# A change to a kernel

A Trainium2 kernel in Tile for eight cores. Each change is traced through the code before it is run; then its result is given, and at the end why.

## The inputs

From the reference program:

~~~python
kernel_name = 'mk_xattn_ffn_d1_seqx_r4_ef2cb3'
~~~

The reference program's inputs, by name, type and shape, before any split over the cores:

~~~text
x: bfloat16 [16, 256, 512]
fside_S2_0: bfloat16 [256]
ctx_2048: bfloat16 [16, 256, 512]
L0_xattn_k: bfloat16 [32, 512]
L0_ffn_gate_w: bfloat16 [64, 512]
L0_ffn_gate_up_proj: bfloat16 [64, 512, 384]
L0_ffn_down_proj: bfloat16 [64, 192, 512]
L0_ffn_shared_gate_w: bfloat16 [384, 512]
L0_ffn_shared_up_w: bfloat16 [384, 512]
L0_ffn_shared_down_w: bfloat16 [512, 384]
~~~

## The kernel

This version passes the check below. Parts that the changes do not touch are left out, as marked.

~~~python
import concourse.bass as bass
from concourse import mybir
from concourse.libnrt import PhysicalAddress, get_dma_mask_from_physical, logical_to_physical_core_id
from concourse.masks import make_identity
F16 = mybir.dt.float16
BF = mybir.dt.bfloat16
F32 = mybir.dt.float32
I32 = mybir.dt.int32
U32 = mybir.dt.uint32
ALU = mybir.AluOpType
ACT = mybir.ActivationFunctionType
AX = mybir.AxisListType
MESH = ("core_a", "core_b", "hbm")
NB, NH, NI, L, P = 16, 4, 8, 512, 128
NL = 11
NE = NB - NL
PL, PE_ = 8 * NL, 16 * NE
W = 520
EPS = 1e-5
def input_shard_spec():
    return {
        "x": (None, MESH, None),
        "ctx_2048": (None, MESH, None),
        "fside_S2_0": (MESH,),
        "L0_xattn_k": (MESH, None),
        "L0_ffn_gate_up_proj": (MESH, None, None),
        "L0_ffn_down_proj": (MESH, None, None),
    }
def kernel(tc, ins, outs):
# ... lines 30 to 33 left out
    gw_d = ins["L0_ffn_gate_w"]
    gu_d, dn_d = ins["L0_ffn_gate_up_proj"], ins["L0_ffn_down_proj"]
    sg_d, su_d, sd_d = ins["L0_ffn_shared_gate_w"], ins["L0_ffn_shared_up_w"], ins["L0_ffn_shared_down_w"]
    kp = nc.dram_tensor("kpad", [NH, 640], BF)
    agd = nc.dram_tensor("agd", [8, NH, P, L], F16)
    snd = nc.dram_tensor("snd", [2048 + 1024, W], BF)
    x2d = nc.dram_tensor("x2d", [NH * P, L], BF)
    dense = nc.dram_tensor("dense", [4096 + 1024, L], BF)
    from contextlib import ExitStack
    def rev(ap):
        return ap[:, ::-1]
    with ExitStack() as es:
        cst = es.enter_context(tc.sbuf_pool(name="cst", bufs=1))
        wk = es.enter_context(tc.sbuf_pool(name="wk", bufs=2))
        ps = es.enter_context(tc.psum_pool(name="ps", bufs=1))
        st1 = es.enter_context(ExitStack())
        yp = st1.enter_context(tc.sbuf_pool(name="yp", bufs=1))
        def pst(shape, dt, tag, bufs):
            return ps.tile(shape, dt, name=tag, tag=tag, bufs=bufs)
        zk = cst.tile([NH, 128], BF, name="zk")
        nc.vector.memset(zk[:], 0.0)
        wz = cst.tile([P, L], F16, name="wz")
        nc.vector.memset(wz[:], 0.0)
        x_sb = cst.tile([P, NH, L], BF, name="x_sb", tag="rc0")
        c_sb = cst.tile([P, NH, L], BF, name="c_sb", tag="rc1")
        T = cst.tile([P, NH, L], BF, name="T", tag="rc2")
        kap = kp[:, :]
        skb = cst.tile([P, 32], BF, name="skb")
        gw = yp.tile([64, L], BF, name="gw")
        sgw = yp.tile([P, 3, L], BF, name="sgw")
        suw = yp.tile([P, 3, L], BF, name="suw")
        sdw = cst.tile([P, 4, 384], BF, name="sdw")
        wgA = [cst.tile([P, 4, 4, 2, P], BF, name="wgA%d" % q) for q in range(2)]
        wgB = [cst.tile([P, 4, 4, 2, 64], BF, name="wgB%d" % q) for q in range(2)]
        wdn = cst.tile([P, 8, 2, L], BF, name="wdn")
        zt = yp.tile([P, 4, W], BF, name="zt")
        def load_xc(h):
            nc.sync.dma_start(out=x_sb[:, h, :], in_=x_d[:, h * NI:(h + 1) * NI, :].rearrange("b i l -> i b l"))
            nc.sync.dma_start(out=c_sb[:, h, :], in_=c_d[:, h * NI:(h + 1) * NI, :].rearrange("b i l -> i b l"))
        with tc.manual_schedule(engines={mybir.EngineType.SP, mybir.EngineType.Activation}):
            nc.scalar.dma_start(out=kp[:, 128:640], in_=k_d[:, :])
            warm = cst.tile([NH, 1], F32, name="warm")
            nc.scalar.activation(out=warm[:], in_=zk[:, 0:1], func=ACT.Exp)
            nc.sync.dma_start(out=x_sb[:, 0, :], in_=x_d[:, 0:NI, :].rearrange("b i l -> i b l"))
            nc.scalar.dma_start(out=kp[:, 0:128], in_=zk[:])
            nc.sync.dma_start(out=c_sb[:, 0, :], in_=c_d[:, 0:NI, :].rearrange("b i l -> i b l"))
            nc.sync.dma_start(out=skb[:], in_=sk_d[:].unsqueeze(0).to_broadcast([P, 32]))
            for h in range(NH):
                (nc.sync if h else nc.scalar).dma_start(out=T[:, h, :], in_=bass.AP(kap.tensor, 1 + 640 * h, [[1, P], [1, L]]))
                if h + 1 < NH:
                    load_xc(h + 1)
            nc.sync.dma_start(out=gw[:], in_=gw_d[:, :])
            nc.sync.dma_start(out=sgw[:], in_=sg_d[:, :].rearrange("(a p) f -> p a f", p=P))
            nc.sync.dma_start(out=suw[:], in_=su_d[:, :].rearrange("(a p) f -> p a f", p=P))
            nc.sync.dma_start(out=sdw[:], in_=sd_d[:, :].rearrange("(a p) f -> p a f", p=P))
            for e in range(8):
                gue = gu_d[e].rearrange("(p a) (k c) -> p (a k) c", a=4, k=2)
                nc.sync.dma_start(out=wgA[e // 4][:, e % 4].rearrange("p a k c -> p (a k) c"), in_=gue[:, :, 0:P])
                nc.sync.dma_start(out=wgB[e // 4][:, e % 4].rearrange("p a k c -> p (a k) c"), in_=gue[:, :, P:192])
            nc.sync.dma_start(out=wdn[:, :, 0, :], in_=dn_d[:, 0:P, :].rearrange("e p l -> p e l"))
            nc.sync.dma_start(out=wdn[64:P, :, 1, :], in_=dn_d[:, P:192, :].rearrange("e p l -> p e l"))
        idh = cst.tile([P, P], F16, name="idh")
        idb = cst.tile([P, P], BF, name="idb")
        E = cst.tile([P, NB], F16, name="E")
        Sel = cst.tile([P, 8 * 144], F16, name="Sel")
        Mi = cst.tile([P, NI], F32, name="Mi")
        skm = cst.tile([P, NH, NI], F32, name="skm")
        skp = cst.tile([P, NH], F32, name="skp")
        Bo = cst.tile([P, NH, P], F16, name="Bo")
        U = cst.tile([P, P], F16, name="U")
        Ui = cst.tile([P, P], F16, name="Ui")
        io_t = cst.tile([P, 32], F32, name="io_t")
        io_p = cst.tile([P, 1], F32, name="io_p")
        io_1 = cst.tile([P, P, 4], BF, name="io_1")
        th = cst.tile([P, 4], F32, name="th")
        io_e = cst.tile([P, P, 8], F16, name="io_e")
        dump = cst.tile([P, 8], F32, name="dump")
        pi = cst.tile([P, 1], I32, name="pi")
        pr = cst.tile([P, 2], I32, name="pr")
        prf = cst.tile([P, 2], F32, name="prf")
        E8 = cst.tile([P, 8], F32, name="E8")
        R8 = cst.tile([P, P], F16, name="R8")
        rs2 = cst.tile([P, 4, 8], F16, name="rs2")
        rst = cst.tile([P, 8, 32], F16, name="rst")
        RH = cst.tile([P, 8, 68], F16, name="RH")
        mhalf = cst.tile([P, 1], F32, name="mhalf")
        ones = cst.tile([P, 1], F32, name="ones")
        gwT = cst.tile([P, 4, 64], BF, name="gwT")
        eb = cst.tile([P, 8, W], BF, name="eb")
        xe = cst.tile([PE_, 2, L], BF, name="xe")
        xq = cst.tile([PL, 4, L], BF, name="xq")
        fe = cst.tile([PE_, 2, L], BF, name="fe")
        falle = cst.tile([PE_, 2, 8, L], BF, name="falle")
        def keep_warm(n):
            hot = pst([P, L], F32, "sm", 1)
            for _ in range(n):
                nc.tensor.matmul(hot[:], lhsT=wz[:, 0:P], rhs=wz[:], start=True, stop=True)
        def const_0():
            nc.gpsimd.memset(mhalf[:], -0.5)
            nc.gpsimd.memset(ones[:], 1.0)
            nc.gpsimd.memset(idh[:], 0.0)
            nc.gpsimd.affine_select(out=idh[:], in_=idh[:], pattern=[[-1, P]], compare_op=ALU.not_equal, fill=1.0, base=0, channel_multiplier=1)
            nc.vector.memset(Sel[:], 0.0)
        def const_1():
            with nc.allow_low_precision(reason="0/1 entries"):
                nc.vector.tensor_reduce(out=E[:], in_=idh[:].rearrange("p (i b) -> p b i", b=NB), axis=AX.X, op=ALU.add)
            nc.vector.tensor_copy(Sel[:].rearrange("p (j x) -> p j x", x=144)[:, :, 0:NB], E[:].unsqueeze(1).to_broadcast([P, NI, NB]))
            nc.vector.tensor_copy(idb[:], idh[:])
        def const_2():
            nc.vector.tensor_reduce(out=Mi[:], in_=idh[:].rearrange("p (i b) -> p i b", b=NB), axis=AX.X, op=ALU.add)
            nc.vector.tensor_tensor(out=skm[:], in0=skb[:].rearrange("p (h i) -> p h i", i=NI), in1=Mi[:].unsqueeze(1).to_broadcast([P, NH, NI]), op=ALU.mult)
            nc.vector.tensor_reduce(out=skp[:], in_=skm[:], axis=AX.X, op=ALU.add)
        def const_Bo(h):
            nc.gpsimd.tensor_scalar(out=Bo[:, h, :].rearrange("p (j b) -> p j b", b=NB), in0=E[:].unsqueeze(1).to_broadcast([P, NI, NB]), scalar1=skp[:, h:h + 1], scalar2=None, op0=ALU.mult)
        def const_3():
            tg = pst([P, 4, 64], BF, "sm", 1)
            for f in range(4):
                nc.tensor.transpose(tg[:, f, :], gw[:, f * P:(f + 1) * P], idb[0:64, 0:64])
            nc.scalar.copy(gwT[:], tg[:])
        def const_4():
            nc.gpsimd.memset(zt[:], 0.0)
            nc.gpsimd.memset(eb[:, :, L:W], 0.0)
            for q in range(4):
                nc.sync.dma_start(out=snd[q * 512:(q + 1) * 512, :].rearrange("(p a) f -> p a f", a=4), in_=zt[:])
        def const_5():
            nc.gpsimd.memset(U[:], 1.0)
            nc.gpsimd.affine_select(out=U[:], in_=U[:], pattern=[[1, P]], compare_op=ALU.is_gt, fill=0.0, base=0, channel_multiplier=-1)
            nc.gpsimd.memset(Ui[:], 1.0)
            nc.gpsimd.affine_select(out=Ui[:], in_=Ui[:], pattern=[[1, P]], compare_op=ALU.is_ge, fill=0.0, base=0, channel_multiplier=-1)
            nc.gpsimd.iota(io_e[:], pattern=[[1, P], [0, 8]], base=0, channel_multiplier=0, allow_small_or_imprecise_dtypes=True)
            nc.gpsimd.iota(io_t[:], pattern=[[1, 32]], base=0, channel_multiplier=0, allow_small_or_imprecise_dtypes=True)
            nc.gpsimd.iota(io_p[:], pattern=[[1, 1]], base=0, channel_multiplier=1, allow_small_or_imprecise_dtypes=True)
            nc.gpsimd.iota(th[:], pattern=[[1, 4]], base=0, channel_multiplier=0, allow_small_or_imprecise_dtypes=True)
            nc.gpsimd.iota(io_1[:], pattern=[[1, P], [0, 4]], base=1, channel_multiplier=0, allow_small_or_imprecise_dtypes=True)
            nc.gpsimd.iota(dump[:], pattern=[[128, 8]], base=2048, channel_multiplier=1, allow_small_or_imprecise_dtypes=True)
            nc.gpsimd.iota(pi[:], pattern=[[1, 1]], base=0, channel_multiplier=1)
        def const_6():
            nc.gpsimd.memset(rs2[:], 1.0)
            nc.gpsimd.memset(rs2[:, :, 0:1], 0.0)
            nc.gpsimd.memset(rst[:], 1.0)
            nc.gpsimd.memset(rst[:, :, 0:1], 0.0)
            nc.gpsimd.memset(RH[:, :, 35:36], 1.0)
            nc.vector.tensor_scalar(out=pr[:, 0:1], in0=pi[:], scalar1=7, scalar2=9, op0=ALU.bitwise_and, op1=ALU.logical_shift_left)
            nc.vector.tensor_scalar(out=pr[:, 1:2], in0=pi[:], scalar1=3, scalar2=None, op0=ALU.logical_shift_right)
            nc.vector.tensor_reduce(out=E8[:], in_=idh[:].rearrange("p (b r) -> p r b", r=8), axis=AX.X, op=ALU.add)
            nc.vector.tensor_tensor(out=R8[:].rearrange("p (b r) -> p b r", r=8), in0=U[:].rearrange("p (b r) -> p b r", r=8), in1=E8[:].unsqueeze(1).to_broadcast([P, 16, 8]), op=ALU.mult)
            nc.vector.tensor_copy(prf[:], pr[:])
            nc.vector.tensor_copy(RH[:, :, 33:35], prf[:].unsqueeze(1).to_broadcast([P, 8, 2]))
        WT_g = cst.tile([P, 4, 384], BF, name="WT_g")
        WT_u = cst.tile([P, 4, 384], BF, name="WT_u")
        WT_d = cst.tile([P, 3, L], BF, name="WT_d")
        def weight_T(blocks):
            t = pst([P, 8, P], BF, "y", 2)
            q = 0
            for src, dst, n, a in blocks:
                for f in range(n):
                    nc.tensor.transpose(t[:, q + f, :], src[:, a, f * P:(f + 1) * P], idb[:])
                q += n
            q = 0
            for src, dst, n, a in blocks:
                nc.scalar.copy(dst[:, :, a * P:(a + 1) * P], t[:, q:q + n, :])
                q += n
        xnT = cst.tile([P, 4, NH, P], F16, name="xnT", tag="rc3")
        x2b = yp.tile([P, NH, L], BF, name="x2b")
        S = cst.tile([64, NB, NH, NI], BF, name="S")
        RT = cst.tile([P, 8, 32], BF, name="RT")
        rs_x = cst.tile([P, NH], F32, name="rs_x")
        mv_x = cst.tile([P, NH, 2], F32, name="mv_x")
        hq = cst.tile([P, 3, 4, PL], F16, name="hq")
        he = cst.tile([P, 3, 2, PE_], F16, name="he")
        vs, crs, ws, vcT, css, accs, xns, lgs, mxs, nms, exs, sms, rss, mvs, wts = ({} for _ in range(15))
        kvs, ys, yes, ycs = {}, {}, {}, {}
        def stats_x(h):
            st = wk.tile([P, 6], F32, name="stx")
            nc.vector.bn_stats(out=st[:], in_=x_sb[:, h, :])
            nc.vector.bn_aggr(out=mv_x[:, h, :], in_=st[:])
            nc.vector.tensor_scalar(out=rs_x[:, h:h + 1], in0=mv_x[:, h, 1:2], scalar1=EPS, scalar2=None, op0=ALU.add)
            nc.gpsimd.tensor_tensor(out=rs_x[:, h:h + 1], in0=rs_x[:, h:h + 1], in1=mhalf[:], op=ALU.pow)
        def prep(h):
            crs[h] = wk.tile([P, L], F16, name="cr")
            nc.gpsimd.tensor_copy(crs[h][:], c_sb[:, h, ::-1])
            vs[h] = wk.tile([P, L], F16, name="v")
            nc.vector.tensor_scalar(out=vs[h][:], in0=x_sb[:, h, ::-1], scalar1=mv_x[:, h, 0:1], scalar2=rs_x[:, h:h + 1], op0=ALU.subtract, op1=ALU.mult)
        def prep_w(h):
            ws[h] = wk.tile([P, L], F16, name="w_")
            nc.gpsimd.tensor_tensor(out=ws[h][:], in0=vs[h][:], in1=crs[h][:], op=ALU.mult)
        def prep_T(h):
            t = pst([P, 8, P], F16, "tp", 1)
            for m in range(4):
                nc.tensor.transpose(t[:, m, :], vs[h][:, (3 - m) * P:(4 - m) * P], idh[:])
            for m in range(4):
                nc.tensor.transpose(t[:, 4 + m, :], crs[h][:, (3 - m) * P:(4 - m) * P], idh[:])
            vcT[h] = wk.tile([P, 8, P], F16, name="vcT")
            nc.scalar.copy(vcT[h][:], t[:])
        def kv(s):
            h, g = divmod(s, 4)
            kvs[s] = yp.tile([P, 4, 2, P], F16, name="KV", bufs=4)
            for jj in range(2):
                j = g * 2 + jj
                va = vcT[h][:, 0:4, :].rearrange("p m (i b) -> p m i b", b=NB)
                ca = vcT[h][:, 4:8, j * 16:(j + 1) * 16].unsqueeze(2).to_broadcast([P, 4, NI, NB])
                nc.vector.tensor_tensor(out=kvs[s][:, :, jj, :].rearrange("p m (i b) -> p m i b", b=NB), in0=va, in1=ca, op=ALU.mult)
        def Y(s):
            h, g = divmod(s, 4)
            y = ys[s] = pst([P, 2, L], F32, "y", 2)
            for jj in range(2):
                for m in range(4):
                    nc.tensor.matmul(y[:, jj, m * P:], lhsT=kvs[s][:, m, jj, :], rhs=T[:, h, 0:L - m * P], start=(m == 0), stop=(m == 3), skip_group_check=True)
        def YE(s):
            yes[s] = yp.tile([P, 2, L], F16, name="ye", bufs=3)
            nc.scalar.copy(yes[s][:], ys[s][:])
        def YC(s):
            h, g = divmod(s, 4)
            ycs[s] = yp.tile([P, 2, L], F16, name="yc", bufs=3)
            nc.vector.tensor_tensor(out=ycs[s][:], in0=yes[s][:], in1=c_sb[:, h, :].unsqueeze(1).to_broadcast([P, 2, L]), op=ALU.mult)
        def SL(s):
            h, g = divmod(s, 4)
            if g == 0:
                accs[h] = pst([P, L], F32, "acc", 2)
                nc.tensor.matmul(accs[h][:], lhsT=idb[:], rhs=x_sb[:, h, :], start=True, stop=False)
            if g == 3:
                nc.tensor.matmul(accs[h][:], lhsT=idh[:], rhs=css[h][:], start=False, stop=False)
            for jj in range(2):
                j = g * 2 + jj
                nc.tensor.matmul(accs[h][:], lhsT=Sel[:, j * P:(j + 1) * P], rhs=ycs[s][:, jj, :], start=False, stop=(j == 7))
        def SP(h):
            sp_ = pst([P, L], F32, "sm", 1)
            nc.tensor.matmul(sp_[:], lhsT=Bo[:, h, :], rhs=ws[h][:], start=True, stop=True)
            lgs["sp"] = sp_
        def CS(h):
            css[h] = wk.tile([P, L], F16, name="cs")
            nc.vector.tensor_tensor(out=css[h][:], in0=lgs["sp"][:, ::-1], in1=c_sb[:, h, :], op=ALU.mult)
        def ln_a(h):
            st = wk.tile([P, 6], F32, name="bst")
            mvs[h] = wk.tile([P, 2], F32, name="bmv")
            rss[h] = wk.tile([P, 1], F32, name="brs")
            nc.vector.bn_stats(out=st[:], in_=accs[h][:])
            nc.vector.bn_aggr(out=mvs[h][:], in_=st[:])
            nc.vector.tensor_scalar(out=rss[h][:], in0=mvs[h][:, 1:2], scalar1=EPS, scalar2=None, op0=ALU.add)
            nc.gpsimd.tensor_tensor(out=rss[h][:], in0=rss[h][:], in1=mhalf[:], op=ALU.pow)
        n_ag = [0]
        def ln_b(h, cc):
            nb = wk.tile([P, 1], F32, name="nb")
            nc.vector.scalar_tensor_tensor(out=nb[:], in0=mvs[h][:, 0:1], scalar=-1.0, in1=rss[h][:], op0=ALU.mult, op1=ALU.mult)
            xns[h] = wk.tile([P, L], F16, name="xn")
            nc.scalar.activation(out=xns[h][:], in_=accs[h][:], func=ACT.Identity, bias=nb[:], scale=rss[h][:])
            n_ag[0] += cc.remote_dma_broadcast_einops(agd[:, h, :, :], xns[h][:], remote_sem=sem_ag, repeat="R p l -> S R p l")
            nc.scalar.copy(x2b[:, h, :], accs[h][:])
            nc.sync.dma_start(out=x2d[h * P:(h + 1) * P, :], in_=x2b[:, h, :])
        def g_T(h):
            t3 = pst([P, 4, P], F16, "tp", 1)
            for m in range(4):
                nc.tensor.transpose(t3[:, m, :], xns[h][:, m * P:(m + 1) * P], idh[:])
            nc.scalar.copy(xnT[:, :, h, :], t3[:])
        def g_lg(h):
            lg = lgs[h] = pst([P, 64], F32, "sm", 1)
            for f in range(4):
                nc.tensor.matmul(lg[:], lhsT=xnT[:, f, h, :], rhs=gwT[:, f, :], start=(f == 0), stop=(f == 3))
            mxs[h] = wk.tile([P, 8], F32, name="mx")
            nc.vector.max(out=mxs[h][:], in_=lg[:])
            nms[h] = wk.tile([P, 1], F32, name="nm")
            nc.vector.tensor_scalar(out=nms[h][:], in0=mxs[h][:, 0:1], scalar1=-1.0, scalar2=None, op0=ALU.mult)
        def g_ex(h):
            exs[h] = wk.tile([P, 64], F32, name="ex")
            sms[h] = wk.tile([P, 1], F32, name="smx")
            nc.scalar.activation(out=exs[h][:], in_=lgs[h][:], func=ACT.Exp, bias=nms[h][:], scale=1.0, accum_out=sms[h][:])
        def g_wt(h):
            rc = wk.tile([P, 1], F32, name="rc")
            nc.vector.reciprocal(rc[:], sms[h][:])
            nc.vector.tensor_scalar(out=exs[h][:], in0=exs[h][:], scalar1=rc[:], scalar2=1e-30, op0=ALU.mult, op1=ALU.max)
            wts[h] = wk.tile([P, 64], BF, name="wt")
            nc.vector.scalar_tensor_tensor(out=wts[h][:], in0=lgs[h][:], scalar=mxs[h][:, 5:6], in1=exs[h][:], op0=ALU.is_ge, op1=ALU.mult)
        def g_S(h):
            t4 = pst([64, P], BF, "sm", 1)
            nc.tensor.transpose(t4[:], wts[h][:], idb[:])
            nc.vector.tensor_copy(S[:, :, h, :].rearrange("e b j -> e j b"), t4[:].rearrange("e (j b) -> e j b", b=NB))
        def sh_mm(dst, W, a, lo, hi):
            for f in range(4):
                nc.tensor.matmul(dst[:, lo:hi], lhsT=W[:, f, a * P:(a + 1) * P], rhs=xnT[:, f].rearrange("p h t -> p (h t)")[:, lo:hi], start=(f == 0), stop=(f == 3))
        with tc.collective(replica_groups=G8, shared_outs=[agd[:], RT[:]], sems=2) as cc:
            sem_ag, sem_rt = cc.sems
            with tc.manual_schedule(engines={mybir.EngineType.PE, mybir.EngineType.DVE, mybir.EngineType.Activation, mybir.EngineType.Pool}):
# ... lines 316 to 327 left out
                for s in range(16):
# ... lines 329 to 360 left out
                    elif g == 2:
# ... lines 362 to 371 left out
                        if h >= 2:
                            g_S(h - 2)
                    else:
                        YC(s - 1)
                        if s + 2 < 16:
# ... lines 377 to 394 left out
                g_wt(2)
                weight_T([(suw, WT_u, 4, 0), (suw, WT_u, 4, 1)])
                g_S(2)
                ln_b(3, cc)
                gu_p = pst([P, 2, L], F32, "y", 2)
                sh_mm(gu_p[:, 0, :], WT_g, 0, 0, 384)
                g_T(3)
                sh_mm(gu_p[:, 1, :], WT_u, 0, 0, 256)
                g_lg(3)
                g_ex(3)
                g_wt(3)
                weight_T([(sgw, WT_g, 4, 2), (suw, WT_u, 4, 2)])
                g_S(3)
            for w in range(2):
                nc.sync.dma_start(out=xe[:, w, :], in_=x2d[:, :].rearrange("(w t b) l -> w t b l", w=2, b=NB)[w][:, NL:NB])
            for q in range(4):
                nc.sync.dma_start(out=xq[:, q, :], in_=x2d[:, :].rearrange("(m q b) l -> q m b l", q=4, b=NB)[q][:, 0:NL])
            n_rt = cc.remote_dma_broadcast_einops(RT[:], S[:].rearrange("e b h j -> e b (h j)"), remote_sem=sem_rt,
                                                  rearrange="R (S a) b t -> S (b R) a t")
            cc.wait_inc(sem_rt, n_rt, acquire=[RT[:]])
            cc.wait_inc(sem_ag, n_ag[0], acquire=[agd[:]])
        M = cst.tile([P, 8, 32], F16, name="M")
        C = cst.tile([P, 8, 32], F16, name="C")
        ge = cst.tile([P, 2, P, 8], F16, name="ge")
        be = cst.tile([P, 2, 8], F16, name="be")
        RHn = cst.tile([P, 8, 68], F16, name="RHn")
        Gs = cst.tile([P, 8, 4], F32, name="Gs")
        r0 = cst.tile([P, 8], F32, name="r0")
        cm = cst.tile([P, 8, 32], F32, name="cm")
        eq = cst.tile([P, 8, 32], F32, name="eq")
        u_ = cst.tile([P, 8], F32, name="u_")
        row = cst.tile([P, 8], F32, name="row")
        gi = cst.tile([P, 8], I32, name="gi")
        sr = cst.tile([P, 8], F32, name="sr")
        si = cst.tile([P, 8], I32, name="si")
        ww = cst.tile([P, 8], F32, name="ww")
        gx = cst.tile([P, 8, L], F16, name="gx")
        K = cst.tile([P, 8, 32], F16, name="K")
        cnt = cst.tile([P, 4, 8], F16, name="cnt")
        ci = cst.tile([P, 4, 8], F16, name="ci")
        RB = cst.tile([P, 2, 8, 4], F16, name="RB")
        bf_ = cst.tile([P, 8, 32], F16, name="bf_")
        D4 = cst.tile([P, 8, 4], F32, name="D4")
        uq = cst.tile([P, 8], F32, name="uq")
        bd = cst.tile([P, 8, 31], F16, name="bd")
        ui = cst.tile([P, 8], I32, name="ui")
        Bs = cst.tile([P, 8, 4], F32, name="Bs")
        g4 = cst.tile([P, 8, 4], F32, name="g4")
        hp_ = cst.tile([P, 8], F32, name="hp_")
        cv = cst.tile([P, 8], F32, name="cv")
        pos = cst.tile([P, 8], F32, name="pos")
        okv = cst.tile([P, 8], F32, name="okv")
        ov = cst.tile([P, 8], BF, name="ov")
        ovs = cst.tile([P, 8, 8], BF, name="ovs")
        ovn = cst.tile([P, 1], F32, name="ovn")
        ovi = cst.tile([1, 1], I32, name="ovi")
        giu, siu = gi[:].bitcast(U32), si[:].bitcast(U32)
        agf = agd[:].rearrange("r h p l -> (r h p) l")
        HV = (slice(0, 4), slice(4, 8))
        def early(ap):
            return ap.rearrange("p (m q b) -> p m q b", q=4, b=NB)[:, :, :, 0:NL]
        def late(ap):
            return ap.rearrange("p (t b) -> p t b", b=NB)[:, :, NL:NB]
        def by_q(ap):
            return ap.rearrange("p q (m b) -> p m q b", b=NL)
        def by_w(ap):
            return ap.rearrange("p w (t b) -> p (w t) b", b=NE)
        def sh_act(a, gu_p):
            sg = wk.tile([P, 512], F16, name="sg")
            nc.scalar.activation(out=sg[:], in_=gu_p[:, 0, :], func=ACT.Silu)
            nc.vector.tensor_tensor(out=by_q(hq[:, a]), in0=early(gu_p[:, 1, :]), in1=early(sg[:]), op=ALU.mult)
            nc.vector.tensor_tensor(out=by_w(he[:, a]), in0=late(gu_p[:, 1, :]), in1=late(sg[:]), op=ALU.mult)
        with tc.manual_schedule(engines={mybir.EngineType.PE, mybir.EngineType.DVE, mybir.EngineType.Activation, mybir.EngineType.Pool}):
            sh_mm(gu_p[:, 0, :], WT_g, 0, 384, 512)
            sh_mm(gu_p[:, 1, :], WT_u, 0, 256, 512)
            nc.vector.tensor_scalar(out=M[:], in0=RT[:], scalar1=0.0, scalar2=None, op0=ALU.is_gt)
            nc.vector.tensor_tensor_scan(out=C[:].rearrange("p e t -> p (e t)"), data0=rst[:].rearrange("p e t -> p (e t)"), data1=M[:].rearrange("p e t -> p (e t)"), initial=0.0, op0=ALU.mult, op1=ALU.add)
            sh_act(0, gu_p)
            nc.scalar.copy(RH[:, :, 36:68], RT[:])
            nc.scalar.copy(RH[:, :, 0:32], C[:])
            gu1 = pst([P, 2, L], F32, "y", 2)
            sh_mm(gu1[:, 0, :], WT_g, 1, 0, 512)
            sh_mm(gu1[:, 1, :], WT_u, 1, 0, 512)
            bp = pst([P, 2, 8], F32, "sm", 1)
            nc.tensor.matmul(bp[:, 0, :], lhsT=U[:], rhs=C[:, :, 31], start=True, stop=True)
            nc.tensor.matmul(bp[:, 1, :], lhsT=Ui[:], rhs=C[:, :, 31], start=True, stop=True)
            nc.vector.tensor_scalar(out=be[:], in0=bp[:], scalar1=255.0, scalar2=None, op0=ALU.min)
            nc.vector.tensor_copy(RH[:, :, 32], be[:, 0, :])
            nc.scalar.mul(RHn[:], RH[:], -1.0)
            for w in range(2):
                nc.vector.tensor_tensor(out=ge[:, w], in0=io_e[:], in1=be[:, w, :].unsqueeze(1).to_broadcast([P, P, 8]), op=ALU.is_ge)
            gu2 = pst([P, 2, L], F32, "y", 2)
            sh_mm(gu2[:, 0, :], WT_g, 2, 0, 512)
            sh_act(1, gu1)
            Gp = []
# ... lines 490 to 495 left out
            def each(f):
                for q in range(2):
                    f(q, HV[q])
# ... lines 499 to 521 left out
            def bucket_1():
                nc.vector.tensor_tensor(out=K[:], in0=C[:], in1=be[:, 0, :].unsqueeze(2).to_broadcast([P, 8, 32]), op=ALU.add)
                nc.vector.scalar_tensor_tensor(out=K[:], in0=K[:], scalar=128.0, in1=M[:], op0=ALU.is_le, op1=ALU.mult)
                with nc.allow_low_precision(reason="counts up to 8"):
                    nc.vector.tensor_reduce(out=cnt[:].rearrange("p q e -> p e q"), in_=K[:].rearrange("p e (m q) -> p e q m", q=4), axis=AX.X, op=ALU.add)
                nc.vector.tensor_tensor_scan(out=ci[:].rearrange("p q e -> p (q e)"), data0=rs2[:].rearrange("p q e -> p (q e)"), data1=cnt[:].rearrange("p q e -> p (q e)"), initial=0.0, op0=ALU.mult, op1=ALU.add)
            def bucket_2():
                rp = pst([P, NH], F32, "acc", 2)
                nc.tensor.matmul(rp[:], lhsT=R8[:], rhs=ci[:, :, 7], start=True, stop=True)
                nc.vector.tensor_tensor(out=ci[:], in0=ci[:], in1=cnt[:], op=ALU.subtract)
                nc.vector.tensor_tensor(out=RB[:, 0], in0=ci[:].rearrange("p q e -> p e q"), in1=rp[:].unsqueeze(1).to_broadcast([P, 8, NH]), op=ALU.add)
                nc.vector.tensor_scalar(out=RB[:, 1], in0=RB[:, 0], scalar1=-1.0, scalar2=None, op0=ALU.mult)
            def bucket_3():
                Bp = pst([P, 8, NH], F32, "acc", 2)
                for e in range(8):
                    for w in range(2):
                        nc.tensor.matmul(Bp[:, e, :], lhsT=ge[:, w, :, e], rhs=RB[:, w, e, :], start=(w == 0), stop=(w == 1))
                nc.vector.tensor_tensor(out=bd[:], in0=bf_[:, :, 1:32], in1=bf_[:, :, 0:31], op=ALU.subtract)
                nc.vector.tensor_tensor(out=bf_[:, :, 1:32], in0=bd[:], in1=cm[:, :, 1:32], op=ALU.mult)
                nc.vector.tensor_tensor(out=bf_[:, :, 0], in0=bf_[:, :, 0], in1=cm[:, :, 0], op=ALU.mult)
                nc.vector.tensor_copy(ui[:], u_[:])
                nc.vector.tensor_scalar(out=ui[:], in0=ui[:], scalar1=3, scalar2=None, op0=ALU.bitwise_and)
                nc.vector.tensor_copy(uq[:], ui[:])
                nc.vector.tensor_reduce(out=D4[:], in_=bf_[:].rearrange("p e (m q) -> p e q m", q=4), axis=AX.X, op=ALU.add)
                nc.vector.tensor_tensor(out=g4[:], in0=uq[:].unsqueeze(2).to_broadcast([P, 8, NH]), in1=th[:].unsqueeze(1).to_broadcast([P, 8, NH]), op=ALU.is_equal)
                nc.vector.tensor_tensor(out=row[:], in0=row[:], in1=Gs[:, :, 2], op=ALU.add)
                nc.vector.tensor_tensor(out=D4[:], in0=Bp[:], in1=D4[:], op=ALU.add)
            def bucket_4():
                nc.vector.tensor_tensor(out=cv[:], in0=u_[:], in1=uq[:], op=ALU.subtract)
                nc.vector.tensor_tensor(out=Bs[:], in0=D4[:], in1=g4[:], op=ALU.mult)
                nc.vector.scalar_tensor_tensor(out=cv[:], in0=cv[:], scalar=NL / 4.0, in1=Gs[:, :, 2], op0=ALU.mult, op1=ALU.add)
                nc.vector.tensor_reduce(out=pos[:], in_=Bs[:], axis=AX.X, op=ALU.add)
                nc.vector.tensor_scalar(out=eb[:, :, L], in0=cv[:], scalar1=1.0, scalar2=None, op0=ALU.add)
                nc.vector.scalar_tensor_tensor(out=hp_[:], in0=Gs[:, :, 2], scalar=NL - 0.5, in1=Gs[:, :, 3], op0=ALU.is_le, op1=ALU.mult)
                nc.vector.scalar_tensor_tensor(out=okv[:], in0=pos[:], scalar=63.5, in1=hp_[:], op0=ALU.is_le, op1=ALU.mult)
                nc.vector.scalar_tensor_tensor(out=sr[:], in0=Gs[:, :, 1], scalar=0.125, in1=pos[:], op0=ALU.mult, op1=ALU.add)
                nc.vector.scalar_tensor_tensor(out=sr[:], in0=uq[:], scalar=512.0, in1=sr[:], op0=ALU.mult, op1=ALU.add)
                nc.vector.tensor_tensor(out=sr[:], in0=sr[:], in1=dump[:], op=ALU.subtract)
                nc.vector.tensor_tensor(out=sr[:], in0=sr[:], in1=okv[:], op=ALU.mult)
                nc.vector.tensor_tensor(out=si[:], in0=sr[:], in1=dump[:], op=ALU.add)
                nc.vector.tensor_tensor(out=ov[:], in0=Gs[:, :, 3], in1=okv[:], op=ALU.subtract)
            gxTs, gys, hds, scat = {}, {}, {}, []
            sls = [cst.tile([P, 2, P], F16, name="sl%d" % q) for q in range(2)]
            for q in range(2):
                nc.gpsimd.memset(sls[q][:], 0.0)
            def x_T(e):
                t = pst([P, 4, P], F16, "sm" if e % 2 else "tp", 1)
                for f in range(4):
                    nc.tensor.transpose(t[:, f, :], gx[:, e, :].rearrange("s (p a) -> s a p", a=4)[:, f, :], idh[:])
                gxTs[e] = wk.tile([P, 4, P], F16, name="gxT")
                nc.vector.tensor_copy(gxTs[e][:], t[:])
            def x_gu(e):
                gy = pst([P, 2, L], F32, "y", 2)
                gu = gy[:, 0, 0:384].rearrange("p (a t) -> p a t", a=3)
                for a in range(3):
                    for f in range(4):
                        w = wgA[e // 4][:, e % 4, f, a, :] if a < 2 else wgB[e // 4][:, e % 4, f].rearrange("p k c -> p (k c)")
                        nc.tensor.matmul(gu[:, a, :], lhsT=w, rhs=gxTs[e][:, f, :], start=(f == 0), stop=(f == 3))
                sl = sls[e % 2]
                nc.scalar.activation(out=sl[:, 0, :], in_=gu[:, 0, :], func=ACT.Silu)
                nc.scalar.activation(out=sl[64:P, 1, :], in_=gu[0:64, 2, :], func=ACT.Silu)
                hds[e] = wk.tile([P, 2, P], F16, name="hd")
                nc.vector.tensor_tensor(out=hds[e][:], in0=gu[:, 1:3, :], in1=sl[:], op=ALU.mult)
            def x_dn(e):
                eo = pst([P, L], F32, "acc", 2)
                nc.tensor.matmul(eo[:], lhsT=hds[e][:, 0, :], rhs=wdn[:, e, 0, :], start=True, stop=False)
                nc.tensor.matmul(eo[:], lhsT=hds[e][64:P, 1, :], rhs=wdn[64:P, e, 1, :], start=False, stop=True)
                nc.scalar.activation(out=eb[:, e, 0:L], in_=eo[:], func=ACT.Copy, scale=ww[:, e:e + 1])
                d = nc.gpsimd.indirect_dma_start(out=snd[:, :], out_offset=bass.IndirectOffsetOnAxis(ap=siu[:, e:e + 1], axis=0),
                                                 in_=eb[:, e, :], in_offset=None)
                for p in scat:
                    tc.declare_no_dep(d.ins, p.ins, reason="the rows of two experts' slots differ")
                scat.append(d)
            bucket_1()
            bucket_2()
            x_T(0)
        st1.close()
        fl = es.enter_context(tc.sbuf_pool(name="fl", bufs=1))
        falls = [fl.tile([PL, 8, L], BF, name="fall%d" % q) for q in range(4)]
        rcv = [cst.tile([P, 4, W], BF, name="rcv%d" % q, tag="rc%d" % q) for q in range(4)]
        fin = cst.tile([P, NH, L], BF, name="fin")
        with tc.collective(replica_groups=G8, shared_outs=[r[:] for r in rcv] + [ovs[:], falle[:]] + [f[:] for f in falls], sems=10) as cc:
            with tc.manual_schedule(engines={mybir.EngineType.PE, mybir.EngineType.DVE, mybir.EngineType.Activation, mybir.EngineType.Pool, mybir.EngineType.SP}):
                for e in range(8):
                    if e + 1 < 8:
                        x_T(e + 1)
                    x_gu(e)
                    if e == 0:
                        bucket_3()
                        n1 = cc.remote_dma_broadcast_einops(falle[:], fe[:], remote_sem=cc.sems[4], repeat="R p w l -> S p w R l")
                        cc.wait_inc(cc.sems[4], n1, acquire=[falle[:]])
                    if e == 1:
                        bucket_4()
                        n1 = cc.remote_dma_broadcast_einops(ovs[:], ov[:], remote_sem=cc.sems[5], repeat="R p e -> S p R e")
                        cc.wait_inc(cc.sems[5], n1, acquire=[ovs[:]])
                    if e == 4:
                        for w in range(2):
                            nc.sync.dma_start(out=out[:, :, :].rearrange("b (r w t) l -> w t b r l", w=2, t=16)[w][:, NL:NB], in_=falle[:, w])
                    if e >= 1:
                        x_dn(e - 1)
                x_dn(7)
                for q in range(4):
                    n1 = cc.remote_dma_broadcast_einops(rcv[q][:], snd[q * 512:(q + 1) * 512, :], remote_sem=cc.sems[q], rearrange="R (S a k) n -> S (k R) a n", sizes={"a": 4})
                    for p in scat:
                        tc.add_manual_dep(cc.last_trigger.ins, p.ins.name, mybir.DependencyInfo(mybir.DependencyClass.Sync, mybir.DependencyReason.DATA), reason="every expert's rows")
                    cc.wait_inc(cc.sems[q], n1, acquire=[rcv[q][:]])
                os_ = []
                for q in range(4):
                    o = pst([PL, L], F32, "acc" if q < 2 else "y", 2)
                    os_.append(o)
                    for a in range(3):
                        nc.tensor.matmul(o[:], lhsT=hq[:, a, q, :], rhs=WT_d[:, a, :], start=(a == 0), stop=False)
                    nc.tensor.matmul(o[:], lhsT=idb[0:PL, 0:PL], rhs=xq[:, q, :], start=False, stop=False)
                keep_warm(8)
                for q in range(4):
                    cl = wk.tile([P, 4], BF, name="cl")
                    nc.vector.tensor_copy(cl[:], rcv[q][:, :, L])
                    oh = wk.tile([P, PL, 4], BF, name="oh")
                    nc.vector.tensor_tensor(out=oh[:], in0=io_1[:, 0:PL], in1=cl[:].unsqueeze(1).to_broadcast([P, PL, 4]), op=ALU.is_equal)
                    for a in range(4):
                        nc.tensor.matmul(os_[q][:], lhsT=oh[:, :, a], rhs=rcv[q][:, a, 0:L], start=False, stop=(a == 3))
                    nc.scalar.copy(fin[0:PL, q, :], os_[q][:])
                nc.vector.tensor_reduce(out=ovn[:], in_=ovs[:].rearrange("p r e -> p (r e)"), axis=AX.X, op=ALU.add)
                on_ = pst([1, 1], F32, "sm", 1)
                nc.tensor.matmul(on_[:], lhsT=ovn[:], rhs=ones[:], start=True, stop=True)
                nc.vector.tensor_copy(ovi[:], on_[:])
            for arm in tc.SwitchCoreId([mybir.EngineType.Pool, mybir.EngineType.SP], n=512):
                rank = arm.logical % 8
                phys = [logical_to_physical_core_id(arm.logical - rank + r, arm.node_id_4, trn_type="TRN2") for r in range(8)]
                pa = PhysicalAddress.from_phys(phys[0], node_id=arm.node_id_4)
                total = sum(bin(get_dma_mask_from_physical(p, phys[0])).count("1") for p in phys[1:])
                for q in range(4):
                    if rank == 0:
                        nc.gpsimd.tensor_copy(falls[q][:, 0], fin[0:PL, q])
                        cc.wait_inc(cc.sems[6 + q], total, acquire=[falls[q][:]])
                        nc.sync.dma_start(out=out[:, :, :].rearrange("b (r m q) l -> q m b r l", m=8, q=4)[q][:, 0:NL], in_=falls[q][:])
                    else:
                        cc.remote_dma(falls[q][:, rank], fin[0:PL, q], remote_sem=cc.sems[6 + q], pid=pa.pnc, routing_id=pa.rid,
                                      dma_engine_mask=get_dma_mask_from_physical(arm.pa.phys, phys[0]))
        full = nc.values_load(ovi[:], min_val=0, max_val=65536)
        with tc.If(full > 0):
            fs, fi = cst.tile([P, 8], F32, name="fs"), cst.tile([P, 8], I32, name="fi")
            rout = cst.tile([P, NH, L], BF, name="rout", tag="gx")
            x2r = cst.tile([P, NH, L], BF, name="x2r", tag="rc0")
            zr = cst.tile([P, 4, L], BF, name="zr", tag="rc1")
            fallf = [cst.tile([P, 8, L], BF, name="fallf%d" % h, tag=("wgA0", "wgA1", "wgB0", "wgB1")[h]) for h in range(NH)]
            nc.sync.dma_start(out=x2r[:], in_=x2d[:, :].rearrange("(h p) l -> p h l", p=P))
            nc.vector.memset(zr[:], 0.0)
            for q in range(8):
                nc.sync.dma_start(out=dense[q * 512:(q + 1) * 512, :].rearrange("(p a) f -> p a f", a=4), in_=zr[:])
            nc.vector.tensor_scalar(out=dump[:], in0=dump[:], scalar1=2048.0, scalar2=None, op0=ALU.add)
            nc.vector.tensor_tensor(out=fs[:], in0=row[:], in1=dump[:], op=ALU.subtract)
            nc.vector.tensor_tensor(out=fs[:], in0=fs[:], in1=Gs[:, :, 3], op=ALU.mult)
            nc.vector.tensor_tensor(out=fi[:], in0=fs[:], in1=dump[:], op=ALU.add)
            fiu = fi[:].bitcast(U32)
            for e in range(8):
                nc.gpsimd.indirect_dma_start(out=dense[:, :], out_offset=bass.IndirectOffsetOnAxis(ap=fiu[:, e:e + 1], axis=0),
                                             in_=eb[:, e, 0:L], in_offset=None, compute_op=ALU.add)
            with tc.collective(replica_groups=G8, shared_outs=[rout[:]], shared_ins=[dense[:]], sems=1) as cc:
                n1 = cc.remote_dma_broadcast_einops(rout[:], dense[0:4096, :], remote_sem=cc.sems[0], reduce="R (S h p) n -> S p h n", op=ALU.add, sizes={"h": NH})
                cc.wait_inc(cc.sems[0], n1, acquire=[rout[:]], acquire_for_writing=[dense[:]])
            hid = cst.tile([P, 3, NH * P], F16, name="hid", tag="rc3")
            for a in range(3):
                nc.vector.tensor_copy(early(hid[:, a, :]), by_q(hq[:, a]))
                nc.vector.tensor_copy(late(hid[:, a, :]), by_w(he[:, a]))
            for h in range(NH):
                o = pst([P, L], F32, "acc", 2)
# ... lines 689 to 691 left out
                nc.vector.tensor_tensor(out=fin[:, h, :], in0=o[:], in1=rout[:, h, :], op=ALU.add)
            with tc.collective(replica_groups=G8, shared_outs=[f[:] for f in fallf], sems=1) as cc:
                n1 = sum(cc.remote_dma_broadcast_einops(fallf[h][:], fin[:, h], remote_sem=cc.sems[0], repeat="R p l -> S p R l") for h in range(NH))
                cc.wait_inc(cc.sems[0], n1, acquire=[f[:] for f in fallf])
            for h in range(NH):
                nc.sync.dma_start(out=out[:, :, :].rearrange("b (r h j) l -> h j b r l", j=NI, h=NH)[h], in_=fallf[h][:])
~~~

## The check

Each version is built for the chip and then run in the instruction-level simulator with its race detector on. The run must end, and the outputs must be finite and agree with the reference within bounds. A version can fail by a data race, a semaphore race, a deadlock, NaN or inf, wrong values, a read of memory that it has not written, or a refusal by the build. The simulator fills memory that was never written with NaN and refuses most reads of bytes that still belong to an earlier tile. Tile gives a tile its slot at its first write; tiles of one tag take their slots in the order in which the code first writes them, while other ready work may be reordered; a deadlock over slots is found when the kernel is built.

## Change 1, to the kernel above

~~~diff
--- before.py
+++ after.py
@@ -63,8 +63,8 @@
         sgw = yp.tile([P, 3, L], BF, name="sgw")
         suw = yp.tile([P, 3, L], BF, name="suw")
         sdw = cst.tile([P, 4, 384], BF, name="sdw")
-        wgA = [cst.tile([P, 4, 4, 2, P], BF, name="wgA%d" % q) for q in range(2)]
-        wgB = [cst.tile([P, 4, 4, 2, 64], BF, name="wgB%d" % q) for q in range(2)]
+        wgu = [cst.tile([P, 2, 4, 2, 192], BF, name="wgu%d" % q, tag="big%d" % q) for q in range(4)]
+        sls = [cst.tile([P, 2, P], F16, name="sl%d" % q) for q in range(2)]
         wdn = cst.tile([P, 8, 2, L], BF, name="wdn")
         zt = yp.tile([P, 4, W], BF, name="zt")
         def load_xc(h):
@@ -87,9 +87,7 @@
             nc.sync.dma_start(out=suw[:], in_=su_d[:, :].rearrange("(a p) f -> p a f", p=P))
             nc.sync.dma_start(out=sdw[:], in_=sd_d[:, :].rearrange("(a p) f -> p a f", p=P))
             for e in range(8):
-                gue = gu_d[e].rearrange("(p a) (k c) -> p (a k) c", a=4, k=2)
-                nc.sync.dma_start(out=wgA[e // 4][:, e % 4].rearrange("p a k c -> p (a k) c"), in_=gue[:, :, 0:P])
-                nc.sync.dma_start(out=wgB[e // 4][:, e % 4].rearrange("p a k c -> p (a k) c"), in_=gue[:, :, P:192])
+                nc.sync.dma_start(out=wgu[e // 2][:, e % 2].rearrange("p a k c -> p (a k c)"), in_=gu_d[e].rearrange("(p a) f -> p (a f)", a=4))
             nc.sync.dma_start(out=wdn[:, :, 0, :], in_=dn_d[:, 0:P, :].rearrange("e p l -> p e l"))
             nc.sync.dma_start(out=wdn[64:P, :, 1, :], in_=dn_d[:, P:192, :].rearrange("e p l -> p e l"))
         idh = cst.tile([P, P], F16, name="idh")
@@ -210,12 +208,12 @@
             nc.vector.tensor_scalar(out=rs_x[:, h:h + 1], in0=mv_x[:, h, 1:2], scalar1=EPS, scalar2=None, op0=ALU.add)
             nc.gpsimd.tensor_tensor(out=rs_x[:, h:h + 1], in0=rs_x[:, h:h + 1], in1=mhalf[:], op=ALU.pow)
         def prep(h):
-            crs[h] = wk.tile([P, L], F16, name="cr")
+            crs[h] = yp.tile([P, L], F16, name="cr", bufs=2)
             nc.gpsimd.tensor_copy(crs[h][:], c_sb[:, h, ::-1])
-            vs[h] = wk.tile([P, L], F16, name="v")
+            vs[h] = yp.tile([P, L], F16, name="v", bufs=2)
             nc.vector.tensor_scalar(out=vs[h][:], in0=x_sb[:, h, ::-1], scalar1=mv_x[:, h, 0:1], scalar2=rs_x[:, h:h + 1], op0=ALU.subtract, op1=ALU.mult)
         def prep_w(h):
-            ws[h] = wk.tile([P, L], F16, name="w_")
+            ws[h] = yp.tile([P, L], F16, name="w_", bufs=2)
             nc.gpsimd.tensor_tensor(out=ws[h][:], in0=vs[h][:], in1=crs[h][:], op=ALU.mult)
         def prep_T(h):
             t = pst([P, 8, P], F16, "tp", 1)
@@ -223,7 +221,7 @@
                 nc.tensor.transpose(t[:, m, :], vs[h][:, (3 - m) * P:(4 - m) * P], idh[:])
             for m in range(4):
                 nc.tensor.transpose(t[:, 4 + m, :], crs[h][:, (3 - m) * P:(4 - m) * P], idh[:])
-            vcT[h] = wk.tile([P, 8, P], F16, name="vcT")
+            vcT[h] = yp.tile([P, 8, P], F16, name="vcT", bufs=2)
             nc.scalar.copy(vcT[h][:], t[:])
         def kv(s):
             h, g = divmod(s, 4)
@@ -261,7 +259,7 @@
             nc.tensor.matmul(sp_[:], lhsT=Bo[:, h, :], rhs=ws[h][:], start=True, stop=True)
             lgs["sp"] = sp_
         def CS(h):
-            css[h] = wk.tile([P, L], F16, name="cs")
+            css[h] = yp.tile([P, L], F16, name="cs", bufs=2)
             nc.vector.tensor_tensor(out=css[h][:], in0=lgs["sp"][:, ::-1], in1=c_sb[:, h, :], op=ALU.mult)
         def ln_a(h):
             st = wk.tile([P, 6], F32, name="bst")
@@ -275,7 +273,7 @@
         def ln_b(h, cc):
             nb = wk.tile([P, 1], F32, name="nb")
             nc.vector.scalar_tensor_tensor(out=nb[:], in0=mvs[h][:, 0:1], scalar=-1.0, in1=rss[h][:], op0=ALU.mult, op1=ALU.mult)
-            xns[h] = wk.tile([P, L], F16, name="xn")
+            xns[h] = yp.tile([P, L], F16, name="xn", bufs=2)
             nc.scalar.activation(out=xns[h][:], in_=accs[h][:], func=ACT.Identity, bias=nb[:], scale=rss[h][:])
             n_ag[0] += cc.remote_dma_broadcast_einops(agd[:, h, :, :], xns[h][:], remote_sem=sem_ag, repeat="R p l -> S R p l")
             nc.scalar.copy(x2b[:, h, :], accs[h][:])
@@ -413,6 +411,9 @@
                                                   rearrange="R (S a) b t -> S (b R) a t")
             cc.wait_inc(sem_rt, n_rt, acquire=[RT[:]])
             cc.wait_inc(sem_ag, n_ag[0], acquire=[agd[:]])
+        st1.close()
+        fl = es.enter_context(tc.sbuf_pool(name="fl", bufs=1))
+        wgB = fl.tile([P, 8, 4, 2, 64], BF, name="wgB")
         M = cst.tile([P, 8, 32], F16, name="M")
         C = cst.tile([P, 8, 32], F16, name="C")
         ge = cst.tile([P, 2, P, 8], F16, name="ge")
@@ -465,6 +466,10 @@
             nc.vector.tensor_tensor(out=by_q(hq[:, a]), in0=early(gu_p[:, 1, :]), in1=early(sg[:]), op=ALU.mult)
             nc.vector.tensor_tensor(out=by_w(he[:, a]), in0=late(gu_p[:, 1, :]), in1=late(sg[:]), op=ALU.mult)
         with tc.manual_schedule(engines={mybir.EngineType.PE, mybir.EngineType.DVE, mybir.EngineType.Activation, mybir.EngineType.Pool}):
+            for e in range(8):
+                nc.gpsimd.tensor_copy(wgB[:, e], wgu[e // 2][:, e % 2, :, :, P:192])
+            for q in range(2):
+                nc.gpsimd.memset(sls[q][:], 0.0)
             sh_mm(gu_p[:, 0, :], WT_g, 0, 384, 512)
             sh_mm(gu_p[:, 1, :], WT_u, 0, 256, 512)
             nc.vector.tensor_scalar(out=M[:], in0=RT[:], scalar1=0.0, scalar2=None, op0=ALU.is_gt)
@@ -561,9 +566,6 @@
                 nc.vector.tensor_tensor(out=si[:], in0=sr[:], in1=dump[:], op=ALU.add)
                 nc.vector.tensor_tensor(out=ov[:], in0=Gs[:, :, 3], in1=okv[:], op=ALU.subtract)
             gxTs, gys, hds, scat = {}, {}, {}, []
-            sls = [cst.tile([P, 2, P], F16, name="sl%d" % q) for q in range(2)]
-            for q in range(2):
-                nc.gpsimd.memset(sls[q][:], 0.0)
             def x_T(e):
                 t = pst([P, 4, P], F16, "sm" if e % 2 else "tp", 1)
                 for f in range(4):
@@ -575,7 +577,7 @@
                 gu = gy[:, 0, 0:384].rearrange("p (a t) -> p a t", a=3)
                 for a in range(3):
                     for f in range(4):
-                        w = wgA[e // 4][:, e % 4, f, a, :] if a < 2 else wgB[e // 4][:, e % 4, f].rearrange("p k c -> p (k c)")
+                        w = wgu[e // 2][:, e % 2, f, a, 0:P] if a < 2 else wgB[:, e, f].rearrange("p k c -> p (k c)")
                         nc.tensor.matmul(gu[:, a, :], lhsT=w, rhs=gxTs[e][:, f, :], start=(f == 0), stop=(f == 3))
                 sl = sls[e % 2]
                 nc.scalar.activation(out=sl[:, 0, :], in_=gu[:, 0, :], func=ACT.Silu)
@@ -592,25 +594,27 @@
                 for p in scat:
                     tc.declare_no_dep(d.ins, p.ins, reason="the rows of two experts' slots differ")
                 scat.append(d)
+            x_T(0)
             bucket_1()
-            bucket_2()
-            x_T(0)
-        st1.close()
-        fl = es.enter_context(tc.sbuf_pool(name="fl", bufs=1))
         falls = [fl.tile([PL, 8, L], BF, name="fall%d" % q) for q in range(4)]
         rcv = [cst.tile([P, 4, W], BF, name="rcv%d" % q, tag="rc%d" % q) for q in range(4)]
         fin = cst.tile([P, NH, L], BF, name="fin")
         with tc.collective(replica_groups=G8, shared_outs=[r[:] for r in rcv] + [ovs[:], falle[:]] + [f[:] for f in falls], sems=10) as cc:
             with tc.manual_schedule(engines={mybir.EngineType.PE, mybir.EngineType.DVE, mybir.EngineType.Activation, mybir.EngineType.Pool, mybir.EngineType.SP}):
                 for e in range(8):
-                    if e + 1 < 8:
-                        x_T(e + 1)
-                    x_gu(e)
                     if e == 0:
-                        bucket_3()
+                        x_gu(0)
+                        x_T(1)
+                        bucket_2()
                         n1 = cc.remote_dma_broadcast_einops(falle[:], fe[:], remote_sem=cc.sems[4], repeat="R p w l -> S p w R l")
                         cc.wait_inc(cc.sems[4], n1, acquire=[falle[:]])
+                    else:
+                        if e + 1 < 8:
+                            x_T(e + 1)
+                        x_gu(e)
                     if e == 1:
+                        bucket_3()
+                    if e == 2:
                         bucket_4()
                         n1 = cc.remote_dma_broadcast_einops(ovs[:], ov[:], remote_sem=cc.sems[5], repeat="R p e -> S p R e")
                         cc.wait_inc(cc.sems[5], n1, acquire=[ovs[:]])
@@ -664,7 +668,7 @@
             rout = cst.tile([P, NH, L], BF, name="rout", tag="gx")
             x2r = cst.tile([P, NH, L], BF, name="x2r", tag="rc0")
             zr = cst.tile([P, 4, L], BF, name="zr", tag="rc1")
-            fallf = [cst.tile([P, 8, L], BF, name="fallf%d" % h, tag=("wgA0", "wgA1", "wgB0", "wgB1")[h]) for h in range(NH)]
+            fallf = [cst.tile([P, 8, L], BF, name="fallf%d" % h, tag="big%d" % h) for h in range(NH)]
             nc.sync.dma_start(out=x2r[:], in_=x2d[:, :].rearrange("(h p) l -> p h l", p=P))
             nc.vector.memset(zr[:], 0.0)
             for q in range(8):
~~~

### Trace

1. The hunks in order.
 - The `wgA`/`wgB` tiles become four `wgu` tiles `[P, 2, 4, 2, 192]` under tags `big0`..`big3`. `sls` is declared earlier, in `cst`.
 - The two weight DMAs per expert become one.
 - `cr`, `v`, `w_`, `vcT`, `cs` and `xn` move from `wk` to `yp` with `bufs=2`.
 - `st1.close()` and pool `fl` move up to just after the first collective. A new `wgB` `[P, 8, 4, 2, 64]` lives in `fl`.
 - Pool copies fill `wgB`, and the `sls` memsets move in front of `sh_mm`.
 - `x_gu` indexes `wgu` and the new `wgB`.
 - `x_T(0)` goes ahead of `bucket_1`, and `bucket_2` goes into trip e=0 after `x_gu(0)` and `x_T(1)`. `bucket_3` moves from trip 0 to trip 1, and `bucket_4` with the `ovs` broadcast from trip 1 to trip 2.
 - `fallf` takes the `big` tags.

2. Weight layout. Is the single DMA the same data? `gu_d[e].rearrange("(p a) f -> p (a f)", a=4)` puts row 4p+a at free position a·384+f, and the tile side has (a, k, c) with k·192+c = f. Each side carries 4·384 = 1536 elements per partition. The old view gave `wgA[..., a, k, :]` columns k·192 to k·192+127, and the new operand `wgu[e // 2][:, e % 2, f, a, 0:P]` reads the same ones. For e=0 this is tile 0, half 0; e=3 is tile 1, half 1; e=7 is tile 3, half 1. It agrees.

3. The third operand. `wgB[:, e, f].rearrange("p k c -> p (k c)")` needs a dense 128-column row. The copies write `wgB[:, e]`, shape [P, 4, 2, 64], from `wgu[e // 2][:, e % 2, :, :, P:192]`, also [P, 4, 2, 64], for e = 0..7. All eight are written before `x_gu(0)`. Both operands are SBUF, so the Trainium skill's PSUM page, which bars GpSimd from PSUM, is not offended. This closes on the copies.

4. Space. Each `wgu` is 2·4·2·192·2 = 6144 B, and its slot is raised to 8192 B by `fallf`; four make 32768 B. Before, `wgA` was 2·8192 and the `wgB` tags were raised to 8192 each, so also 32768 B. The moved tiles are 2048 (cr) + 2048 (v) + 2048 (w_) + 4096 (vcT) + 2048 (cs) + 2048 (xn) = 14336 B. `yp` was 1024 + 3072 + 3072 + 4160 + 4096 + 8192 + 6144 + 6144 = 35904 B and becomes 50240 B, while `wk` loses 14336 B. `fl` is 32768 + 8192 = 40960 B and fits under `yp`. The peak of this part stays 50240 B.

5. Early close of `yp`. Does any `yp` tile have a later user in printed code? `gw` ends in `const_3`, `sgw`/`suw` in the last `weight_T`, `x2b` in `ln_b(3)`, `xns[3]` in `g_T(3)` and its broadcast, `yc` in `SL`. The code after the close uses `WT_g`, `WT_u`, `RT` and `x2d`. The first Pool copy into `wgB` must wait for the releases of the bytes it overlays, and all those readers stand earlier in the code and need nothing from the later Pool work. No cycle is visible. Lines 490 to 495 and 499 to 521 are left out and cannot be checked for another use.

6. `sls`. The memsets zero both tiles before `x_gu(0)` writes `sl[:, 0, :]` and `sl[64:P, 1, :]`; partitions 0 to 63 of plane 1 stay zero as `hds` needs. Closed by the moved memsets.

7. PSUM order, first trips. `x_T(0)` takes `tp`, `x_gu(0)` takes `y`, `x_T(1)` takes `sm`, `bucket_2` takes `acc` for `rp`. In trip 1, `x_T(2)` takes `tp`, `x_gu(1)` takes `y`, `bucket_3` takes `acc` for `Bp`, `x_dn(0)` takes `acc`, the slot of `rp`, whose reader is the DVE add into `RB[:, 0]`, already issued. Each holder's last reader is earlier in the text. No slot cycle here. `bucket_2` also precedes `bucket_3`, which reads `RB`.

8. Now the results of `bucket_4`. It writes `eb[:, :, L]`, `okv`, `sr`, `si` and `ov`. Who reads them, and when? `ov` is read by the broadcast in the same trip-2 block, after it. `eb` and `si` are read in `x_dn`: `ap=siu[:, e:e + 1]` with `in_=eb[:, e, :]`, where `siu` is `si[:].bitcast(U32)`. The call `if e >= 1: x_dn(e - 1)` is not touched by the diff.

9. The loop by hand. Trip 0: `x_gu(0)`, `x_T(1)`, `bucket_2`, the `falle` broadcast, no `x_dn`. Trip 1: `x_T(2)`, `x_gu(1)`, `bucket_3`, then `x_dn(0)`. Trip 2: `x_T(3)`, `x_gu(2)`, `bucket_4`, broadcast of `ov`, `x_dn(1)`. Trips 3 to 7 call `x_dn(2)` to `x_dn(6)`, and the tail `x_dn(7)`. So `x_dn(0)` stands in trip 1 and the only printed writer of `si` stands in trip 2. In the earlier version `bucket_4` was in trip 1, directly ahead of `x_dn(0)`.

10. Could something else supply column 0 of `si`? The printed lines write it only through `nc.vector.tensor_tensor(out=si[:], ...)`. The left-out lines 499 to 521 precede `bucket_1`; slot rows depend on `pos`, made only in `bucket_4`, so nothing printed supports a useful earlier write. Could the dependency tracker reorder the scatter behind the later write? A read traced before a write becomes a write-after-read: the write waits for the read. Pool and DVE also keep text order under `manual_schedule`. The scatter of expert 0 therefore takes its row numbers from bytes that no instruction has written.

11. The same read touches `eb[:, 0, L]`. `const_4` zeroes `eb[:, :, L:W]`, if called in the left-out part, so that column would be finite but hold 0 rather than the tag. With real indices that would give wrong values, but the index read comes first. `ww` has no printed writer in the buckets, so its order is unaffected as far as the text shows.

12. Weighing. Layout and space close on printed lines; for the `yp` close and the PSUM slots no cycle is visible. The moved `bucket_4` leaves `x_dn(0)` reading `si` one trip before its first write, on every schedule. `si` is first written in trip 2, so the read in trip 1 meets never-written memory; such bytes used as offsets would also fall outside `snd`. The forecast is a failure by an unwritten read, with a build-time refusal of the same read as the lesser alternative.

Verdict before the run: it reads memory that it has not written, or goes out of bounds (chance of passing: 4 in 100).

### Result

The version read memory that it had not written, or went out of bounds.

~~~text
concourse.bass_interp.WorkerFailure: Worker process crashed during simulation: 1 (exit code 1), 2 (exit code 1), 3 (exit code 1), 4 (exit code 1), 5 (exit code 1), 6 (exit code 1), 7 (exit code 1), 8 (exit code 1)
Worker 1 raised RuntimeError: Attempt to read data for sbuf tensor si_904 (id: 198) accessed memory that's uninitialized
(The other workers' errors are in this exception's `raised`, and on stderr.)
~~~

## Trying a fix

Step 9 found it: trip 1's `x_dn(0)` scatters by `siu`, the bits of `si_904`, which `bucket_4` fills only in trip 2. The repair joins `bucket_4` to trip 1; delaying `x_dn` would strain the two `hd` slots.

~~~diff
--- before.py
+++ after.py
@@ -615,5 +615,4 @@
                     if e == 1:
                         bucket_3()
-                    if e == 2:
                         bucket_4()
                         n1 = cc.remote_dma_broadcast_einops(ovs[:], ov[:], remote_sem=cc.sems[5], repeat="R p e -> S p R e")
~~~

Trip 1 now runs `x_gu(1)`, `bucket_3`, `bucket_4`, the `ov` broadcast and then `x_dn(0)`, so `si` and the tag column of `eb` are written before their first reader. No tile or byte is added. `rp`, `Bp` and `eo` take the two `acc` slots in turn, each freed by an earlier reader. The remaining risk is a second fault in the moved pool or in the left-out gather lines, which the first error may have hidden. Chance of passing: 88 in 100.

The patched version passed the check.

The run passes, so with `bucket_4` ahead of `x_dn(0)` the simulator refused no read of unwritten bytes on the paths it executed; the patched version was not run on a chip. The patch cures the fault. It gives up one part of the change, the move of `bucket_4` and the `ov` broadcast to trip 2, and keeps `bucket_3` in trip 1. Delaying only the scatter was another place to mend. The pass does not prove the space sums of step 4.

## Why change 1 failed

Tile takes its dependencies from the order in which the code issues the accesses. A read traced ahead of the first write gets no producer; the later write is made to wait for that read. The offset operand of an indirect DMA is such a read. Before the change, `bucket_4` stood ahead of `x_dn(0)` in the text, so Tile made the scatter wait for the write of `si`.

On a chip (not run) the scatter would take leftover SBUF bytes as row numbers: rows at arbitrary places, and the tag column of expert 0 still without the value that `bucket_4` puts there. The code settles that this is harm.

The trace in hindsight. Right, by the real cause. Step 9 decided it by running the trips; step 8 had tied `si` to the scatter, and step 10 closed the question of another writer and of reordering.

Step 10 leaned on the left-out lines 499 to 521 for the absence of an earlier `si` write; the message confirms it. Step 11 depended on a call of `const_4` that is not printed. The passing runs bear it out, since `x_dn` sends all of `eb[:, e, :]` and the columns past `L` have no other printed writer. Step 12 went too far in saying that the unwritten bytes used as offsets would also fall outside `snd`: nothing printed settles what such bytes hold on a chip, and the simulator refused the read itself. The patched version keeps the `yp` close of step 5, which rested partly on left-out lines, and the space of step 4. Its pass shows that both build and run, not that each sum is exact. The lesser alternative in step 12, a build refusal, did not occur: the simulator raised the error.

To carry over. When a block that computes indices is moved to a later loop trip, list every tile it writes and find the first trip whose calls read each one, including reads hidden inside helpers such as an indirect DMA's offset operand.
